# A change to a kernel

A Trainium2 kernel in Tile for eight cores. Each change is traced through the code before it is run; then its result is given, and at the end why.

## The inputs

From the reference program:

~~~python
kernel_name = 'mk_seq_preln_d1_jaxref_r8_403096'
~~~

The reference program's inputs, by name, type and shape, before any split over the cores:

~~~text
L0_attn_inputs: bfloat16 [8, 1024, 128]
L0_attn_ln_gamma: bfloat16 [128]
L0_attn_ln_beta: bfloat16 [128]
L0_attn_Wq: bfloat16 [16, 16]
L0_attn_bq: bfloat16 [16]
L0_attn_Wk: bfloat16 [16, 16]
L0_attn_bk: bfloat16 [16]
L0_attn_Wv: bfloat16 [16, 16]
L0_attn_bv: bfloat16 [16]
L0_attn_Wp: bfloat16 [16, 16]
L0_attn_u_bias: bfloat16 [8, 16]
L0_attn_v_bias: bfloat16 [8, 16]
L0_attn_Wo: bfloat16 [128, 128]
L0_attn_bo: bfloat16 [128]
L0_ffn_Wr1: bfloat16 [128, 64]
L0_ffn_br1: bfloat16 [64]
L0_ffn_ln_scale: bfloat16 [64]
L0_ffn_ln_bias: bfloat16 [64]
L0_ffn_Wr2: bfloat16 [64, 8]
L0_ffn_br2: bfloat16 [8]
L0_ffn_W1: bfloat16 [8, 128, 1024]
L0_ffn_b1: bfloat16 [8, 1024]
L0_ffn_W2: bfloat16 [8, 512, 128]
L0_ffn_b2: bfloat16 [8, 128]
~~~

## The kernel

This version passes the check below.

~~~python
import math
import numpy as np
import concourse.bass as bass
import concourse.tile as tile
from concourse import mybir
BF = mybir.dt.bfloat16
F32 = mybir.dt.float32
AF = mybir.ActivationFunctionType
OP = mybir.AluOpType
AX = mybir.AxisListType
S, E, H, DH, NT = 1024, 128, 8, 16, 8
NEX, FF = 8, 512
ISC = 1.0 / math.sqrt(128.0)
NPRE = 0
BOUND2 = 64.0 * 75.0 * 75.0
def input_shard_spec():
    return {"L0_attn_inputs": (("core_a", "core_b", "hbm"), None, None)}
def _consts():
    import ml_dtypes
    bf = ml_dtypes.bfloat16
    p = np.arange(128)
    h, c = p // 16, p % 16
    ident = np.eye(128)
    bd = (h[:, None] == h[None, :]).astype(float)
    P0 = np.zeros((128, 2, 128))
    P1 = np.zeros((128, 2, 128))
    P2 = np.zeros((128, 2, 128))
    for i in range(128):
        g, hl = divmod(h[i], 4)
        P0[i, g, 32 * hl + c[i]] = 1
        P1[i, g, 32 * hl + 16 + c[i]] = 1
        if c[i] % 2 == 1:
            P2[i, g, 32 * hl + 16 + c[i] - 1] = -1
        else:
            P2[i, g, 32 * hl + 16 + c[i] + 1] = 1
    selE = np.zeros((128, 4))
    for r in range(128):
        if r % 32 < 16:
            selE[r, r // 32] = 1
    emask = np.ones((128, 64))
    emask[127, 56:64] = 0
    sel8 = np.zeros((128, 8))
    sel8[p, h] = 1
    rep = np.zeros((128, 128))
    rep[c, p] = 1
    small = np.concatenate(
        [ident, bd, rep, P1.reshape(128, 256), P2.reshape(128, 256),
         -P2.reshape(128, 256), P0.reshape(128, 256), selE, emask, sel8], axis=1)
    offs = {}
    o = 0
    for n, w in [("ident", 128), ("bd", 128), ("rep", 128), ("P1", 256), ("P2", 256), ("P2n", 256), ("P0", 256),
                 ("selE", 4), ("emask", 64), ("sel8", 8)]:
        offs[n] = (o, w)
        o += w
    div = np.exp(np.arange(0, E, 2, dtype=np.float32) * np.float32(-math.log(10000.0) / E)).astype(np.float64)
    w = div[p // 2]
    n = np.arange(1026)
    C = np.cos(w[:, None] * n)
    Sn = np.sin(w[:, None] * n)
    PE = np.where((p % 2 == 0)[:, None], Sn, C)[:, :1024]
    trig = np.stack([C[:, 1023::-1], Sn[:, 1023::-1], C[:, 1:1025], Sn[:, 1:1025], PE])
    return small.astype(bf), offs, trig.astype(bf), ident.astype(np.float32)
def kernel(tc, ins, outs):
    nc = tc.nc
    out = outs[0][:, :, :]
    I = {k.replace("L0_attn_", "a_").replace("L0_ffn_", "f_"): v[(slice(None),) * len(v.shape)] for k, v in ins.items()}
    V, A, G, T, SY = nc.vector, nc.scalar, nc.gpsimd, nc.tensor, nc.sync
    small_np, offs, trig_np, id32_np = _consts()
    small_d = nc.inline_tensor(small_np, name="csmall")
    trig_d = nc.inline_tensor(trig_np, name="ctrig")
    id32_d = nc.inline_tensor(id32_np, name="cid32")
    from contextlib import ExitStack
    with ExitStack() as ctx:
        pool = ctx.enter_context(tc.sbuf_pool(name="pers", bufs=1))
        ps = ctx.enter_context(tc.psum_pool(name="ps", bufs=1))
        def sc(shape, dt=F32):
            return ps.tile(shape, dt, name="sc", tag="sc", bufs=3)
        def acc(shape, dt=F32):
            return ps.tile(shape, dt, name="acc", tag="acc", bufs=1)
        def cxt(shape, dt=F32):
            return ps.tile(shape, dt, name="cx", tag="cx", bufs=1)
        def t_(shape, dt, name):
            return pool.tile(shape, dt, name=name, tag=name)
        work = ctx.enter_context(tc.sbuf_pool(name="work", bufs=1))
        manual = ExitStack()
        manual.enter_context(tc.manual_schedule())
        x_sb = t_([128, NT, E], BF, "x_sb")
        xv = I["a_inputs"][0].rearrange("(h p t) e -> h p t e", h=2, p=128)
        cs = t_([128, small_np.shape[1]], BF, "cs")
        ws = t_([16, 4, 16], BF, "ws")
        rows = t_([6, 128], BF, "rows")
        eps = t_([128, 4], F32, "eps")
        G.memset(eps[:, 0:1], 1e-10)
        G.memset(eps[:, 1:2], 1.0)
        for hf in range(2):
            SY.dma_start(out=x_sb[:, 4 * hf:4 * hf + 4], in_=xv[hf])
        for i, k in ((3, "Wp"), (0, "Wq"), (1, "Wk"), (2, "Wv")):
            G.dma_start(out=ws[:, i], in_=I["a_" + k][:, :])
        SY.dma_start(out=cs[:, 0:384], in_=small_d[:, 0:384])
        junk = t_([128, 8], F32, "junk")
        A.activation(out=junk[:, 0:1], in_=eps[:, 1:2], func=AF.Sqrt)
        for i, k in enumerate(["ln_gamma", "ln_beta"]):
            SY.dma_start(out=rows[i:i + 1, :], in_=I["a_" + k].unsqueeze(0))
        for i, k in enumerate(["bq", "bk"]):
            A.dma_start(out=rows[4 + i:5 + i, :].rearrange("o (h d) -> o h d", h=8), in_=I["a_" + k].unsqueeze(0).unsqueeze(0).broadcast_to([1, 8, 16]))
        for i, k in enumerate(["u_bias", "v_bias"]):
            SY.dma_start(out=rows[2 + i:3 + i, :], in_=I["a_" + k].rearrange("h d -> (h d)").unsqueeze(0))
        trigs = [work.tile([128, 1024], BF, name="trig%d" % i, tag="gg", bufs=4) for i in range(4)] + [t_([128, 1024], BF, "trig4")]
        SY.dma_start(out=trigs[2][:], in_=trig_d[2])
        SY.dma_start(out=trigs[3][:], in_=trig_d[3])
        SY.dma_start(out=cs[:, 384:], in_=small_d[:, 384:])
        for i in (4, 0, 1):
            SY.dma_start(out=trigs[i][:], in_=trig_d[i])
        def con(n):
            o, w = offs[n]
            return cs[:, o:o + w]
        bvb = t_([128, 16], BF, "bvb")
        SY.dma_start(out=bvb[:], in_=I["a_bv"].partition_broadcast(128))
        bob = t_([128, 128], BF, "bob")
        SY.dma_start(out=bob[:], in_=I["a_bo"].partition_broadcast(128))
        big = pool.tile([128, 16384], BF, name="w1r", tag="big", bufs=1)
        w1 = big[:, 0:8192].rearrange("p (e f) -> p e f", e=NEX)
        SY.dma_start(out=w1, in_=I["f_W1"].rearrange("e d f -> d e f"))
        w1c = big[:, 8192:16384].rearrange("p (e f) -> p e f", e=NEX)
        SY.dma_start(out=w1c, in_=I["f_W1"][:, 0, :].partition_broadcast(128))
        wo = t_([128, 128], BF, "wo")
        SY.dma_start(out=wo[:], in_=I["a_Wo"][:, :])
        id32 = t_([128, 128], F32, "id32")
        SY.dma_start(out=id32[:], in_=id32_d[:, :])
        rb = t_([128, 64], BF, "rb")
        SY.dma_start(out=rb[:], in_=I["f_br1"].partition_broadcast(128))
        lncb = t_([128, 2], BF, "lncb")
        for i, k in enumerate(["ln_scale", "ln_bias"]):
            SY.dma_start(out=lncb[:, i:i + 1], in_=I["f_" + k].unsqueeze(1).unsqueeze(0).broadcast_to([2, 64, 1]))
        br2b = t_([128, 8], BF, "br2b")
        SY.dma_start(out=br2b[:], in_=I["f_br2"].partition_broadcast(128))
        wr1 = t_([128, 64], BF, "wr1")
        SY.dma_start(out=wr1[:], in_=I["f_Wr1"][:, :])
        wr2b = t_([128, 8], BF, "wr2b")
        for i in range(2):
            SY.dma_start(out=wr2b[64 * i:64 * i + 64, :], in_=I["f_Wr2"][:, :])
        b2s = t_([8, 128], BF, "b2s")
        SY.dma_start(out=b2s[:], in_=I["f_b2"][:, :])
        w2 = t_([128, NEX, 4, 128], BF, "w2")
        SY.dma_start(out=w2[:], in_=I["f_W2"].rearrange("e (c f) d -> f e c d", f=128))
        ident = con("ident")
        bd3 = con("bd").rearrange("p (h d) -> p h d", h=8)
        st0 = t_([128, NT, 6], F32, "st0")
        mv0 = t_([128, NT, 2], F32, "mv0")
        r0 = t_([128, NT], F32, "r0")
        nb0 = t_([128, NT], F32, "nb0")
        z = work.tile([128, 2048], BF, name="zq", tag="gT", bufs=3)[:, 0:1024].rearrange("p (t e) -> p t e", t=NT)
        xnT = t_([128, 1032], BF, "xnT")
        colf = t_([128, 8], F32, "colf")
        colb = t_([128, 3], BF, "colb")
        wbd = t_([128, 4, 8, 16], BF, "wbd")
        wpad = t_([128, 2, 8, 32], BF, "wpad")
        wrep = t_([128, 4, 16], BF, "wrep")
        wT = t_([128, 2, 128], BF, "wT")
        wqp = t_([128, 128], BF, "wqp")
        a = t_([128, 1032], BF, "a")
        tCA, tSA, tCB, tSB = [work.tile([128, 1032], BF, name=n, tag=n, bufs=1) for n in ("tCA", "tSA", "tCB", "tSB")]
        QA = t_([128, 2, 1024], BF, "QA")
        QB = t_([128, 2, 1024], BF, "QB")
        K = t_([128, 2, 1032], BF, "K")
        pbias = t_([128, 2, 2], F32, "pbias")
        Vt = t_([128, NT, 8, 32], BF, "Vt")
        Vs = t_([128, NT, 8, 16], BF, "Vs")
        Vd = pool.tile([128, 2, NT, 8, 32], BF, name="Vd", tag="wbc1", bufs=1)
        G.memset(wpad[:], 0.0)
        G.memset(xnT[:, 1024:1032], 0.0)
        G.memset(a[:, 1024:1032], 0.0)
        G.memset(tCB[:, 1024:1032], 0.0)
        G.memset(tSB[:, 1024:1032], 0.0)
        G.memset(K[:, :, 1024:1032], 0.0)
        G.memset(Vt[:, 0:3], 0.0)
        def ln_stats(src, t0, t1, st, mv):
            for t in range(t0, t1):
                V.bn_stats(out=st[:, t, :], in_=src[:, t, :])
            for t in range(t0, t1):
                V.bn_aggr(out=mv[:, t, :], in_=st[:, t, :])
        wr_ps = acc([128, 64])
        T.matmul(wr_ps[:], lhsT=con("rep")[0:16, :], rhs=ws[:].rearrange("p w d -> p (w d)"), start=True, stop=True)
        rw_ps = sc([128, 6], BF)
        T.transpose(rw_ps[:], rows[:], ident[0:6, 0:6])
        def sqrt_r0(hf):
            ts = slice(4 * hf, 4 * hf + 4)
            A.activation(out=r0[:, ts], in_=mv0[:, ts, 1], func=AF.Sqrt, scale=1.0 + 1e-5, bias=eps[:, 0:1])
        def scale_z(hf):
            ts = slice(4 * hf, 4 * hf + 4)
            V.reciprocal(out=r0[:, ts], in_=r0[:, ts])
            V.scalar_tensor_tensor(out=nb0[:, ts], in0=mv0[:, ts, 0], scalar=-1.0, in1=r0[:, ts], op0=OP.mult, op1=OP.mult)
            for t in range(4 * hf + 3, 4 * hf + 4):
                A.activation(out=z[:, t], in_=x_sb[:, t], func=AF.Identity, scale=r0[:, t:t + 1], bias=nb0[:, t:t + 1])
            for t in range(4 * hf, 4 * hf + 3):
                V.tensor_scalar(out=z[:, t], in0=x_sb[:, t], scalar1=mv0[:, t, 0:1], scalar2=r0[:, t:t + 1], op0=OP.subtract, op1=OP.mult)
        def trans_z(hf):
            zp = sc([128, 4, 128], BF)
            for t in range(4):
                T.transpose(zp[:, t], z[:, 4 * hf + t], ident)
            dst = xnT[:, 512 * hf:512 * hf + 512].rearrange("e (p t) -> e t p", t=4)
            if hf == 0:
                A.activation(out=dst, in_=zp[:], func=AF.Identity, scale=colf[:, 0:1], bias=colf[:, 1:2])
            else:
                V.tensor_scalar(out=dst, in0=zp[:], scalar1=colf[:, 0:1], scalar2=colf[:, 1:2], op0=OP.mult, op1=OP.add)
        ln_stats(x_sb, 0, 4, st0, mv0)
        sqrt_r0(0)
        ln_stats(x_sb, 4, 8, st0, mv0)
        A.activation(out=wrep[:], in_=wr_ps[:].rearrange("p (w d) -> p w d", w=4), func=AF.Copy)
        sqrt_r0(1)
        for dst, i in ((wbd[:, 3], 3), (wbd[:, 0], 0), (wpad[:, 0, :, 0:16], 0), (wpad[:, 1, :, 0:16], 1), (wbd[:, 2], 2)):
            G.tensor_tensor(out=dst, in0=bd3, in1=wrep[:, i, :].unsqueeze(1).broadcast_to([128, 8, 16]), op=OP.mult)
        G.memset(Vt[:, 3:8], 0.0)
        G.memset(Vd[64:128, 0], 0.0)
        G.memset(Vd[0:64, 1], 0.0)
        G.memset(Vt[:, :, :, 16:17], 1.0)
        scale_z(0)
        scale_z(1)
        V.tensor_copy(out=colf[:, 0:6], in_=rw_ps[:])
        V.tensor_tensor(out=colb[:, 2:3], in0=colf[:, 4:5], in1=colf[:, 3:4], op=OP.add)
        V.tensor_tensor(out=colb[:, 0:1], in0=colf[:, 4:5], in1=colf[:, 2:3], op=OP.add)
        V.tensor_copy(out=colb[:, 1:2], in_=colf[:, 5:6])
        wT_ps = sc([128, 2, 128], BF)
        for i in range(2):
            T.transpose(wT_ps[:, i], wbd[:, 3 - 3 * i].rearrange("p h d -> p (h d)"), ident)
        A.activation(out=wT[:], in_=wT_ps[:], func=AF.Copy)
        trans_z(0)
        wqp_ps = acc([128, 129])
        T.matmul(wqp_ps[:, 0:128], lhsT=wT[:, 1], rhs=wT[:, 0], start=True, stop=True, skip_group_check=True)
        T.matmul(wqp_ps[:, 128:129], lhsT=wT[:, 0], rhs=colb[:, 2:3], start=False, stop=True, skip_group_check=True)
        V.tensor_copy(out=wqp[:], in_=wqp_ps[:, 0:128])
        V.tensor_copy(out=colf[:, 7:8], in_=wqp_ps[:, 128:129])
        trans_z(1)
        H2 = [slice(0, 512), slice(512, 1024)]
        def P(n, g):
            return con(n)[:, 128 * g:128 * g + 128]
        def wg(i, g):
            return wpad[:, i, 4 * g:4 * g + 4].rearrange("p h d -> p (h d)")
        def projA(hf):
            ap_ = sc([128, 512])
            T.matmul(ap_[:], lhsT=wqp[:], rhs=xnT[:, H2[hf]], start=True, stop=True)
            A.activation(out=a[:, H2[hf]], in_=ap_[:], func=AF.Identity, bias=colf[:, 7:8])
        def mulB(sl):
            V.tensor_tensor(out=tCB[:, sl], in0=a[:, sl], in1=trigs[2][:, sl], op=OP.mult)
            V.tensor_tensor(out=tSB[:, sl], in0=a[:, sl], in1=trigs[3][:, sl], op=OP.mult)
        def mulA(hf):
            sl = H2[hf]
            G.tensor_tensor(out=tCA[:, sl], in0=a[:, sl], in1=trigs[0][:, sl], op=OP.mult)
            G.tensor_tensor(out=tSA[:, sl], in0=a[:, sl], in1=trigs[1][:, sl], op=OP.mult)
        def projK(g, hf, al=acc):
            sl = H2[hf]
            kp = al([128, 512])
            T.matmul(kp[:], lhsT=wg(1, g), rhs=xnT[:, sl], start=True, stop=False)
            T.matmul(kp[:], lhsT=P("P1", g), rhs=trigs[4][:, sl], start=False, stop=True)
            V.tensor_scalar(out=K[:, g, sl], in0=kp[:], scalar1=pbias[:, g, 1:2], scalar2=None, op0=OP.add)
        def projQ(g, A_, hf, al=acc):
            sl = H2[hf]
            qp = al([128, 512])
            rs = sl if A_ else slice(512 * hf + 1, 512 * hf + 513)
            T.matmul(qp[:], lhsT=wg(0, g), rhs=xnT[:, sl], start=True, stop=False)
            T.matmul(qp[:], lhsT=P("P1", g), rhs=(tCA if A_ else tCB)[:, rs], start=False, stop=False)
            T.matmul(qp[:], lhsT=P("P2" if A_ else "P2n", g), rhs=(tSA if A_ else tSB)[:, rs], start=False, stop=True)
            dst = (QA if A_ else QB)[:, g, sl]
            if al is acc:
                V.tensor_scalar(out=dst, in0=qp[:], scalar1=pbias[:, g, 0:1], scalar2=None, op0=OP.add)
            else:
                A.activation(out=dst, in_=qp[:], func=AF.Identity, bias=pbias[:, g, 0:1])
        projA(0)
        projA(1)
        A.activation(out=junk[:, 1:2], in_=a[:, 1023:1024], func=AF.Exp)
        mulA(0)
        pb_ps = acc([128, 2, 2])
        for g in range(2):
            T.matmul(pb_ps[:, g, :], lhsT=P("P0", g), rhs=colb[:, 0:2], start=(g == 0), stop=True, skip_group_check=True)
        mulB(H2[0])
        V.tensor_copy(out=pbias[:], in_=pb_ps[:])
        mulB(slice(512, 520))
        projK(0, 1, sc)
        projQ(0, False, 0, sc)
        projK(0, 0)
        mulA(1)
        wv = wbd[:, 2].rearrange("p h d -> p (h d)")
        bv4 = bvb[:].unsqueeze(1).broadcast_to([128, 32, 16])
        def copyV(hf):
            for h_ in range(2):
                r = slice(64 * h_, 64 * h_ + 64)
                V.tensor_copy(out=Vd[r, h_, 4 * hf:4 * hf + 4], in_=Vt[r, 4 * hf:4 * hf + 4])
        def projV(s, hfs=(0, 1)):
            for hf in hfs:
                vp = acc([128, 4, 128])
                for t in range(4):
                    if s == 0:
                        cl = xnT[:, 512 * hf + 128 * t:512 * hf + 128 * t + 128]
                    else:
                        cl = xnT[:, 512 * hf + t + 1:512 * hf + t + 510:4]
                    T.matmul(vp[:, t], lhsT=cl, rhs=wv, start=(t == 0), stop=True, skip_group_check=True)
                dst = Vt[:, 4 * hf:4 * hf + 4, :, 0:16] if s == 0 else Vs[:, 4 * hf:4 * hf + 4]
                V.tensor_tensor(out=dst.rearrange("p t h d -> p (t h) d"), in0=vp[:].rearrange("p t (h d) -> p (t h) d", h=8), in1=bv4, op=OP.add)
        prod = t_([128, 2, 1024], BF, "prod")
        zt = t_([128, 128], BF, "zt")
        G.memset(zt[:], 0.0)
        def keep_warm(cx, n):
            for _ in range(n):
                T.matmul(cx[:], lhsT=zt[:], rhs=cs[:, 0:512], start=False, stop=False, skip_group_check=True)
        Es = t_([128, NT, 8], F32, "Es")
        xbo = t_([128, NT, 128], F32, "xbo")
        x2 = t_([128, NT, 128], F32, "x2")
        sdp = {}
        def sd_prod(g):
            V.tensor_tensor(out=prod[:, g], in0=QA[:, g], in1=K[:, g, 1:1025], op=OP.mult)
        def sd_mm():
            ep = acc([128, NT, 8])
            sdp[0] = ep
            for t in range(NT):
                o = 512 * (t // 4) + t % 4
                for g in range(2):
                    T.matmul(ep[:, t, 4 * g:4 * g + 4], lhsT=prod[:, g, o:o + 509:4], rhs=con("selE"), start=(t == 0 and g == 0), stop=True, skip_group_check=True)
            A.activation(out=Es[:], in_=ep[:], func=AF.Exp, scale=ISC)
        def sd_mask():
            V.tensor_tensor(out=Es[:], in0=Es[:], in1=con("emask").rearrange("p (t h) -> p t h", t=NT), op=OP.mult)
        sqt = {}
        sqs = {}
        nrm = t_([128, 4], F32, "nrm")
        nr1 = t_([1, 4], F32, "nr1")
        flag = t_([1, 1], mybir.dt.int32, "flag")
        def bound_sq(i):
            src = [a[:, 0:1024], QA[:, 0], QA[:, 1], K[:, 0, 0:1024], K[:, 1, 0:1024]][i]
            if i // 2 not in sqt:
                sqt[i // 2] = work.tile([128, 2048], BF, name="sq", tag="gT", bufs=3)
            sqs[i] = sqt[i // 2][:, 1024 * (i % 2):1024 * (i % 2) + 1024]
            V.tensor_tensor(out=sqs[i], in0=src, in1=src, op=OP.mult)
        bps = {}
        def bound_mm():
            bp = acc([128, 3, 8, 8])
            for t in range(NT):
                for i in range(5):
                    o = ((i + 1) // 2, 4 * ((i + 1) % 2)) if i else (0, 0)
                    w = 4 if i else 8
                    T.matmul(bp[:, o[0], t, o[1]:o[1] + w], lhsT=sqs[i][:, 128 * t:128 * t + 128], rhs=con("selE") if i else con("sel8"),
                             start=(t == 0 and i == 0), stop=True, skip_group_check=True)
            V.tensor_reduce(out=nrm[:, 0:3], in_=bp[:].rearrange("p i t h -> p i (t h)"), op=OP.max, axis=AX.X)
        def bound_fin():
            np_ = acc([1, 3, 128])
            for i in range(3):
                T.transpose(np_[:, i], nrm[:, i:i + 1], id32[:])
            V.tensor_reduce(out=nr1[:, 0:3], in_=np_[:], op=OP.max, axis=AX.X)
            V.tensor_tensor(out=nr1[:, 1:2], in0=nr1[:, 1:2], in1=nr1[:, 2:3], op=OP.mult)
            V.scalar_tensor_tensor(out=nr1[:, 3:4], in0=nr1[:, 0:1], scalar=8.0, in1=nr1[:, 1:2], op0=OP.mult, op1=OP.add)
            V.tensor_scalar(out=flag[:], in0=nr1[:, 3:4], scalar1=BOUND2, scalar2=None, op0=OP.is_le)
        w1p = t_([128, NEX, 2 * FF], BF, "w1p")
        def prep_w1(e, j):
            sl_ = slice(512 * j, 512 * j + 512)
            G.tensor_tensor(out=w1p[:, e, sl_], in0=w1[:, e, sl_], in1=w1c[:, e, sl_], op=OP.subtract)
            if j == 1:
                SY.dma_start(out=w1p[0:1, e], in_=I["f_b1"][e:e + 1, :])
        def segs_of(qf, kt):
            d = kt - 4 * qf
            if d < 0:
                return [(0, 128, QA, 0, 512)]
            if d > 3:
                return [(0, 128, QB, 0, 512)]
            b = 128 * d
            sg = [(0, 64, QB, 0, b)] if d else []
            return sg + [(64, 64, QB, 0, b + 64), (0, 64, QA, b, 512 - b), (64, 64, QA, b + 64, 448 - b)]
        pts = {}
        def score_mm(qf, g, kt):
            q0 = 512 * qf
            sps = {pr: sc([128, 2, 512]) for pr in range(2)}
            seen = set()
            for k0, kn, Qx, qo, w in segs_of(qf, kt):
                for pr in range(2):
                    for j in range(2):
                        rr = slice(64 * pr + 32 * j, 64 * pr + 32 * j + 32)
                        T.matmul(sps[pr][k0:k0 + kn, j, qo:qo + w], lhsT=K[rr, g, 128 * kt + k0:128 * kt + k0 + kn], rhs=Qx[rr, g, q0 + qo:q0 + qo + w],
                                 start=k0 not in seen, stop=True, skip_group_check=True)
                seen.add(k0)
            return sps
        def score_exp(qf, g, kt, pr, sp):
            pt_ = work.tile([128, 1032], BF, name="pt", tag="pt", bufs=8)
            pt = pt_[:, 0:1024].rearrange("p (j q) -> p j q", j=2)
            A.activation(out=pt, in_=sp[:], func=AF.Exp, scale=ISC)
            d = kt - 4 * qf
            qc = 128 * d - 1
            if 0 <= qc < 512:
                G.memset(pt[0:1, :, qc:qc + 1], 0.0)
            if 0 <= d < 4:
                for h_ in range(2):
                    bl = pt[64 * h_:64 * h_ + 64, :, 128 * d + 64 * h_:128 * d + 64 * h_ + 64]
                    G.affine_select(out=bl, in_=bl, pattern=[[0, 2], [1, 64]], compare_op=OP.is_ge, fill=0.0, base=0, channel_multiplier=-1)
                G.memset(pt[64:65, :, 128 * d + 63:128 * d + 64], 0.0)
            pts[qf, g, kt, 2 * pr] = pt[:, 0]
            pts[qf, g, kt, 2 * pr + 1] = pt[:, 1]
        def diag_mm(qf, g, pr):
            sx = sc([128, 2, 512])
            for t in range(4):
                for h_ in range(2):
                    for j in range(2):
                        rr = slice(64 * pr + 32 * j, 64 * pr + 32 * j + 32)
                        o = 512 * qf + 128 * t + 64 * h_
                        T.matmul(sx[64 * h_:64 * h_ + 64, j, 64 * t:64 * t + 64], lhsT=K[rr, g, o:o + 64], rhs=QB[rr, g, o:o + 64], start=(t == 0), stop=True, skip_group_check=True)
            return sx
        def diag_exp(qf, g, pr, sx):
            pt = work.tile([128, 2, 256], BF, name="ptd", tag="ptd", bufs=4)
            A.activation(out=pt[:], in_=sx[:, :, 0:256], func=AF.Exp, scale=ISC)
            for h_ in range(2):
                bl = pt[64 * h_:64 * h_ + 64].rearrange("p j (t q) -> p (j t) q", t=4)
                G.affine_select(out=bl, in_=bl, pattern=[[0, 8], [-1, 64]], compare_op=OP.is_ge, fill=0.0, base=-2, channel_multiplier=1)
            for j in range(2):
                pts[qf, g, "d", 2 * pr + j] = pt[:, j]
        cxs = {}
        cTs = {}
        def pv(qf, g, u, first, last):
            if first:
                cxs[qf, g] = cxt([128, 512])
            cx = cxs[qf, g]
            if u == "d":
                sgl = [(Vd[:, h_, 4 * qf + t], 64 * t, 128 * t + 64 * h_, 64) for t in range(4) for h_ in range(2)]
            else:
                sgl = [(Vt[:, u], 0, 0, 512)]
            for si, (vt, po, qo, w) in enumerate(sgl):
                for hl in range(4):
                    T.matmul(cx[32 * hl:32 * hl + 32, qo:qo + w], lhsT=vt[:, 4 * g + hl, :], rhs=pts[qf, g, u, hl][:, po:po + w],
                             start=(first and si == 0), stop=last, skip_group_check=True)
            if last:
                if g == 0:
                    cTs[qf] = work.tile([128, 2, 512], BF, name="cT", tag="cT", bufs=2)
                V.tensor_copy(out=cTs[qf][:, g], in_=cx[:])
        def copy(hf, out, in_):
            if hf:
                A.activation(out=out, in_=in_, func=AF.Copy)
            else:
                V.tensor_copy(out=out, in_=in_)
        cnT = [t_([128, 4, 128], BF, "cnT%d" % i) for i in range(2)]
        evs = [t_([128, 4, 8, 16], F32, "ev%d" % i) for i in range(2)]
        def sd_ev(qf):
            ts = slice(4 * qf, 4 * qf + 4)
            ev = evs[qf]
            G.tensor_tensor(out=ev[:].rearrange("p t h d -> p (t h) d"), in0=Vs[:, ts].rearrange("p t h d -> p (t h) d"),
                            in1=Es[:, ts].rearrange("p t h -> p (t h)").unsqueeze(2).broadcast_to([128, 32, 16]), op=OP.mult)
        def post_a(qf):
            for _ in post_ag(qf):
                pass
        def post_ag(qf):
            cT = cTs[qf]
            ts = slice(4 * qf, 4 * qf + 4)
            ev = evs[qf]
            ctp = acc([128, 4, 8, 32], BF)
            for t in range(4):
                for g in range(2):
                    T.transpose(ctp[:, t, 4 * g:4 * g + 4].rearrange("p h d -> p (h d)"), cT[:, g, t:t + 509:4], ident)
            den = work.tile([128, 4, 8], F32, name="den", tag="den", bufs=2)
            V.tensor_tensor(out=den[:], in0=ctp[:, :, :, 16], in1=Es[:, ts], op=OP.add)
            V.reciprocal(out=den[:], in_=den[:])
            V.tensor_tensor(out=ev[:].rearrange("p t h d -> p (t h) d"), in0=ctp[:, :, :, 0:16].rearrange("p t h d -> p (t h) d"),
                            in1=ev[:].rearrange("p t h d -> p (t h) d"), op=OP.add)
            cn = work.tile([128, 4, 128], BF, name="cn", tag="cn", bufs=2)
            V.tensor_tensor(out=cn[:].rearrange("p t (h d) -> p (t h) d", h=8), in0=ev[:].rearrange("p t h d -> p (t h) d"),
                            in1=den[:].rearrange("p t h -> p (t h)").unsqueeze(2).broadcast_to([128, 32, 16]), op=OP.mult)
            yield
            cnp = acc([128, 4, 128], BF)
            for t in range(4):
                T.transpose(cnp[:, t], cn[:, t], ident)
            copy(qf, cnT[qf][:], cnp[:])
        mhalf = t_([128, 64], F32, "mhalf")
        G.memset(mhalf[:], -0.5)
        wr1f = t_([128, 64], F32, "wr1f")
        wr2 = t_([128, 2, 8], F32, "wr2")
        wr2g = t_([128, 2, 8], F32, "wr2g")
        lnc = t_([128, 2], F32, "lnc")
        def late_prep():
            V.tensor_copy(out=wr1f[:], in_=wr1[:])
            V.memset(wr2[:], 0.0)
            for i in range(2):
                V.tensor_scalar(out=wr2[64 * i:64 * i + 64, i], in0=wr2b[64 * i:64 * i + 64, :], scalar1=0.5, scalar2=None, op0=OP.mult)
            V.tensor_scalar(out=wr2g[:], in0=wr2[:], scalar1=2.0, scalar2=None, op0=OP.mult)
            V.tensor_copy(out=lnc[:], in_=lncb[:])
        zT1 = [t_([128, 512], BF, "zT1_%d" % i) for i in range(2)]
        wTs = [t_([8, 512], BF, "wTs_%d" % i) for i in range(2)]
        wdr = [nc.dram_tensor("wdr%d" % i, [8, 512], BF) for i in range(2)]
        wbc = [t_([128, 8, 512], BF, "wbc0"), None]
        def rt(n, shape, dt=F32):
            return work.tile(shape, dt, name=n, tag=n, bufs=1)
        def rsqrt4(dst, src, e):
            V.tensor_scalar(out=dst, in0=src, scalar1=e, scalar2=None, op0=OP.add)
            G.tensor_tensor(out=dst, in0=dst, in1=mhalf[:, 0:4], op=OP.pow)
        def post_b(hf):
            ts = slice(4 * hf, 4 * hf + 4)
            op_ = acc([128, 4, 128])
            for t in range(4):
                T.matmul(op_[:, t], lhsT=cnT[hf][:, t], rhs=wo[:], start=(t == 0), stop=True, skip_group_check=True)
            V.tensor_tensor(out=x2[:, ts], in0=op_[:], in1=xbo[:, ts], op=OP.add)
        def router(hf):
            for _ in router_g(hf):
                pass
        def router_g(hf):
            st2, mv2, r2 = rt("st2", [128, 4, 6]), rt("mv2", [128, 4, 2]), rt("r2", [128, 4])
            z2 = rt("z2", [128, 4, 128])
            xh = x2[:, 4 * hf:4 * hf + 4]
            ln_stats(xh, 0, 4, st2, mv2)
            rsqrt4(r2[:], mv2[:, :, 1], 1e-5)
            yield
            for t in range(4):
                V.tensor_scalar(out=z2[:, t], in0=xh[:, t], scalar1=mv2[:, t, 0:1], scalar2=r2[:, t:t + 1], op0=OP.subtract, op1=OP.mult)
            yield
            zp = acc([128, 4, 128])
            for t in range(4):
                T.transpose(zp[:, t], z2[:, t], id32[:])
            zf = rt("zf", [128, 4, 128])
            copy(hf, zf[:], zp[:])
            V.tensor_copy(out=zT1[hf][:], in_=zf[:].rearrange("p a b -> p (a b)"))
            G.memset(zT1[hf][0:1, :], 1.0)
            yield
            hp = acc([128, 4, 64])
            for t in range(4):
                T.matmul(hp[:, t], lhsT=zf[:, t], rhs=wr1f[:], start=(t == 0), stop=True, skip_group_check=True)
            hs = rt("hs", [128, 4, 64])
            V.tensor_tensor(out=hs[:], in0=hp[:], in1=rb[:].unsqueeze(1).broadcast_to([128, 4, 64]), op=OP.add)
            st3, mv3, r3 = rt("st3", [128, 4, 6]), rt("mv3", [128, 4, 2]), rt("r3", [128, 4])
            ln_stats(hs, 0, 4, st3, mv3)
            rsqrt4(r3[:], mv3[:, :, 1], 1e-6)
            yield
            for t in range(4):
                V.tensor_scalar(out=hs[:, t], in0=hs[:, t], scalar1=mv3[:, t, 0:1], scalar2=r3[:, t:t + 1], op0=OP.subtract, op1=OP.mult)
            yield
            gp = acc([128, 2, 128])
            for t in range(2):
                T.transpose(gp[:, t], hs[:, 2 * t:2 * t + 2].rearrange("p a b -> p (a b)"), id32[:])
            gTr = rt("gTr", [128, 2, 128])
            if hf:
                A.activation(out=gTr[:], in_=gp[:], func=AF.Gelu_apprx_tanh, scale=lnc[:, 0:1], bias=lnc[:, 1:2])
            else:
                h3 = rt("h3", [128, 2, 128])
                V.tensor_scalar(out=gTr[:], in0=gp[:], scalar1=lnc[:, 0:1], scalar2=lnc[:, 1:2], op0=OP.mult, op1=OP.add)
                V.tensor_tensor(out=h3[:], in0=gTr[:], in1=gTr[:], op=OP.mult)
                V.tensor_scalar(out=h3[:], in0=h3[:], scalar1=0.7978845608028654 * 0.044715, scalar2=0.7978845608028654, op0=OP.mult, op1=OP.add)
                V.tensor_tensor(out=h3[:], in0=h3[:], in1=gTr[:], op=OP.mult)
                yield
                A.activation(out=h3[:], in_=h3[:], func=AF.Tanh)
                yield
                V.scalar_tensor_tensor(out=gTr[:], in0=h3[:], scalar=1.0, in1=gTr[:], op0=OP.add, op1=OP.mult)
            yield
            lp = acc([128, 4, 8])
            for t in range(2):
                T.matmul(lp[:, 2 * t:2 * t + 2], lhsT=gTr[:, t], rhs=(wr2g if hf else wr2)[:], start=(t == 0), stop=True, skip_group_check=True)
            lg, top = rt("lg", [128, 4, 8]), rt("top", [128, 4, 8])
            V.tensor_tensor(out=lg[:], in0=lp[:], in1=br2b[:].unsqueeze(1).broadcast_to([128, 4, 8]), op=OP.add)
            for t in range(4):
                V.max(out=top[:, t], in_=lg[:, t])
            dm = rt("dm", [128, 4, 2])
            V.tensor_tensor(out=dm[:, :, 0], in0=top[:, :, 0], in1=top[:, :, 1], op=OP.subtract)
            yield
            A.activation(out=dm[:, :, 0], in_=dm[:, :, 0], func=AF.Tanh, scale=0.5)
            yield
            V.tensor_scalar(out=dm[:, :, 1], in0=dm[:, :, 0], scalar1=-0.5, scalar2=0.5, op0=OP.mult, op1=OP.add)
            V.tensor_scalar(out=dm[:, :, 0], in0=dm[:, :, 0], scalar1=0.5, scalar2=0.5, op0=OP.mult, op1=OP.add)
            m1, m2 = rt("m1", [128, 4, 8]), rt("m2", [128, 4, 8])
            for m, k in ((m1, 0), (m2, 1)):
                V.tensor_tensor(out=m[:], in0=lg[:], in1=top[:, :, k:k + 1].broadcast_to([128, 4, 8]), op=OP.is_equal)
                V.tensor_tensor(out=m[:], in0=m[:], in1=dm[:, :, k:k + 1].broadcast_to([128, 4, 8]), op=OP.mult)
            V.tensor_tensor(out=m1[:], in0=m1[:], in1=m2[:], op=OP.add)
            yield
            wp_ = acc([8, 4, 128])
            for t in range(4):
                T.transpose(wp_[:, t], m1[:, t], id32[:])
            copy(hf, wTs[hf][:], wp_[:].rearrange("p a b -> p (a b)"))
            SY.dma_start(out=wdr[hf][:, :], in_=wTs[hf][:])
            for e0, e1 in ((0, 2), (2, 8)):
                SY.dma_start(out=wbc[hf][:, e0:e1], in_=wdr[hf][e0:e1, :].partition_broadcast(128))
        ze = {}
        groups = [(0, 0, 512), (1, 0, 256), (1, 256, 128), (1, 384, 128)]
        def gate(gi, e):
            hf, c0, w = groups[gi]
            z = work.tile([128, 512], BF, name="ze", tag="ze", bufs=5)[:, 0:w]
            if e < (1, 3, 0, 0)[gi]:
                gp = acc([128, 512])
                T.matmul(gp[:, 0:w], lhsT=ident[0:8, e:e + 1].broadcast_to([8, 128]), rhs=wTs[hf][:, c0:c0 + w], start=True, stop=True)
                V.tensor_tensor(out=z, in0=gp[:, 0:w], in1=zT1[hf][:, c0:c0 + w], op=OP.mult)
            else:
                G.tensor_tensor(out=z, in0=wbc[hf][:, e, c0:c0 + w], in1=zT1[hf][:, c0:c0 + w], op=OP.mult)
            ze[gi, e] = z
        hxt = pool.tile([128, 16384], BF, name="hx", tag="big", bufs=1)
        hx = hxt[:, 0:8192].rearrange("p (e c q) -> p e c q", e=4, c=4)
        def pre(e, c):
            xp = acc([128, 512])
            T.matmul(xp[:], lhsT=w1p[:, e, 512 + 128 * c:640 + 128 * c], rhs=zT1[0][:], start=True, stop=True)
            V.tensor_copy(out=hx[:, e, c], in_=xp[:])
        ys = {}
        def second(gi, e, gT):
            hf, c0, w = groups[gi]
            for t in range(w // 128):
                for c in range(4):
                    T.matmul(ys[gi][:, t], lhsT=gT[:, c, 128 * t:128 * t + 128], rhs=w2[:, e, c], start=False, stop=(e == NEX - 1 and c == 3), skip_group_check=True)
        def begin(gi):
            hf, c0, w = groups[gi]
            ys[gi] = (acc if gi == 2 else cxt)([128, w // 128, 128])
            for t in range(w // 128):
                T.matmul(ys[gi][:, t], lhsT=wTs[hf][:, c0 + 128 * t:c0 + 128 * t + 128], rhs=b2s[:], start=(t == 0), stop=False, skip_group_check=True)
        def expert(gi, e, mid):
            hf, c0, w = groups[gi]
            n = min(1024 // w, 4)
            if (gi, e) not in ze:
                gate(gi, e)
            if w > 128:
                gT = work.tile([128, 2048], BF, name="gT", tag="gT", bufs=3)[:, 0:4 * w]
            else:
                gT = work.tile([128, 2, 256], BF, name="gTs", tag="ptd", bufs=4)[:].rearrange("p a b -> p (a b)")
            gT = gT.rearrange("p (c q) -> p c q", c=4)
            for cc in range(4 // n):
                both = sc([128, 2, 512]) if w == 128 else None
                def first(j0, rhs):
                    xg = both[:, 0 if j0 else 1] if both is not None else sc([128, 1024])[:]
                    for j in range(n):
                        c = n * cc + j
                        T.matmul(xg[:, w * j:w * j + w], lhsT=w1p[:, e, j0 + 128 * c:j0 + 128 * c + 128], rhs=rhs, start=(w * j % 512 == 0), stop=True, skip_group_check=True)
                    return xg
                if gi == 0 and e < NPRE:
                    xg = hx[:, e, n * cc:n * cc + n].rearrange("p c q -> p (c q)")
                else:
                    xg = first(512, zT1[hf][:, c0:c0 + w])
                gg = work.tile([128, 1024], BF, name="gg", tag="gg", bufs=4)
                gg = gg[:, 0:n * w]
                xl = first(0, ze[gi, e]) if both is not None else None
                A.activation(out=gg, in_=xg, func=AF.Gelu_apprx_tanh)
                if xl is None:
                    xl = first(0, ze[gi, e])
                if gi == 0 and cc == 1:
                    xb = work.tile([128, 1032], BF, name="xb", tag="pt", bufs=8)[:, 0:1024]
                    A.activation(out=xb, in_=xl, func=AF.Copy)
                    xl = xb
                mid(cc)
                V.tensor_tensor(out=gT[:, n * cc:n * cc + n].rearrange("p c q -> p (c q)"), in0=xl, in1=gg, op=OP.mult)
            return gT
        mine = t_([128, NT * 128], BF, "mine")
        every = [hxt[:, 8192 + 8 * 512 * hf + 8 * c0:8192 + 8 * 512 * hf + 8 * c0 + 8 * w].rearrange("p (r f) -> p r f", r=8) for hf, c0, w in groups]
        def finish(gi):
            hf, c0, w = groups[gi]
            sl = slice(512 * hf + c0, 512 * hf + c0 + w)
            t0, t1 = c0 // 128, (c0 + w) // 128
            V.tensor_tensor(out=mine[:, sl].rearrange("p (t e) -> p t e", e=128), in0=ys[gi][:], in1=x2[:, 4 * hf + t0:4 * hf + t1], op=OP.add)
            with tc.collective(replica_groups=[list(range(8))], shared_outs=[every[gi]], sems=1) as cc:
                (recv,) = cc.sems
                cc.remote_dma_broadcast_einops(every[gi], mine[:, sl], remote_sem=recv, repeat="R p f -> S p R f")
                cc.wait_inc(recv, 16, acquire=[every[gi]])
            SY.dma_start(out=out.rearrange("r (h p t) e -> h p r t e", h=2, p=128)[hf][:, :, t0:t1].rearrange("p r t e -> p r (t e)"), in_=every[gi])
        units = []
        for qf in range(2):
            for g in range(2):
                kts = [4, 5, 6, 7, 0, 1, 2, 3] if qf == 0 else [0, 1, 2, 3, 4, 5, 6, 7]
                for i, kt in enumerate(kts):
                    units.append((qf, g, kt, i))
        if True:
            w1l = [(prep_w1, (i // 2, i % 2)) for i in range(16)]
            def xbo_():
                G.tensor_tensor(out=xbo[:], in0=x_sb[:], in1=bob[:].unsqueeze(1).broadcast_to([128, NT, 128]), op=OP.add)
            half0 = {0: (projQ, (0, True, 0)), 1: (projV, (0, (1,))), 2: (projV, (0, (0,))), 3: (projK, (1, 1)), 4: (projQ, (1, False, 0)), 5: (projK, (1, 0)),
                     6: (projQ, (1, True, 0)), 7: (projQ, (0, True, 1)), 8: (projQ, (1, True, 1)), 9: (projQ, (0, False, 1)), 10: (projQ, (1, False, 1)),
                     11: (projV, (1, (0,))), 12: (projV, (1, (1,))), 13: (sd_mm, ()), 14: (bound_mm, ()), 16: (bound_fin, ())}
            dve0 = {4: (copyV, (0,)), 18: (copyV, (1,)), 1: (mulB, (slice(520, 1024),)), 2: (xbo_, ()), 3: (bound_sq, (0,)), 6: (bound_sq, (3,)), 7: (sd_prod, (0,)), 8: (bound_sq, (1,)),
                    9: (bound_sq, (4,)), 10: (sd_prod, (1,)), 11: (bound_sq, (2,)), 12: (late_prep, ()), 14: (sd_mask, ()), 15: (sd_ev, (0,)), 20: (sd_ev, (1,))}
            pre_l = [(e, c) for e in range(NPRE) for c in range(4)]
            def stage0():
                yield from post_ag(0)
                yield
                post_b(0)
                yield from router_g(0)
            chain = None
            zready = wready = False
            steps = 0
            pend = []
            for n, (qf, g, kt, i) in enumerate(units):
                sps = score_mm(qf, g, kt)
                for pr in range(2):
                    score_exp(qf, g, kt, pr, sps[pr])
                if i in (2, 5):
                    diag_exp(qf, g, i // 4, diag_mm(qf, g, i // 4))
                while len(pend) > 1:
                    pv(*pend.pop(0))
                if n >= 28:
                    keep_warm(cxs[qf, g], 2)
                pend.append((qf, g, kt, i == 0, False))
                if i == 7:
                    pend.insert(len(pend) - 1, (qf, g, "d", False, False))
                    pend[-1] = (qf, g, kt, False, True)
                if n == 18:
                    chain = stage0()
                if chain is not None and next(chain, "end") == "end":
                    chain = None
                    wready = True
                if 4 <= n and w1l:
                    f, args = w1l.pop(0)
                    f(*args)
                for d in (half0, dve0):
                    if n in d:
                        f, args = d.pop(n)
                        f(*args)
                if n >= 24:
                    for _ in range(-(-len(pre_l) // (32 - n))):
                        if pre_l:
                            pre(*pre_l.pop(0))
            while pend:
                pv(*pend.pop(0))
            for a_ in pre_l:
                pre(*a_)
            if chain is not None:
                for _ in chain:
                    pass
            assert not half0 and not dve0 and not w1l
        manual.close()
        rv = nc.values_load(flag[0:1, 0:1], min_val=0, max_val=1)
        with tc.If(rv < 1, label="rowmax"):
            MM = hxt[:, 0:2048].bitcast(mybir.dt.int16)
            DD = hxt[:, 2048:4096].bitcast(mybir.dt.int16)
            G.memset(MM, 1)
            G.memset(DD, 0)
            G.affine_select(out=MM, in_=MM, pattern=[[1, 2048]], compare_op=OP.is_gt, fill=0, base=-1024, channel_multiplier=-1)
            G.affine_select(out=DD, in_=DD, pattern=[[1, 2048]], compare_op=OP.not_equal, fill=1, base=-1025, channel_multiplier=-1)
            cnf = hxt[:, 4096:6144]
            G.memset(cnf, 0.0)
            G.memset(cnf.rearrange("p (t h d) -> p t h d", t=8, h=8)[:, :, :, 16:17], 1.0)
            G.memset(Es[:], 0.0)
            pb = hxt[:, 6144:7168]
            pT = hxt[:, 7168:8192].rearrange("p (k q) -> p k q", k=8)
            km = hxt[:, 8192:9216]
            hm = t_([128, 4], F32, "hm")
            mx = t_([128, 4], F32, "mx")
            sSt = work.tile([128, 2048], BF, name="sS", tag="gT", bufs=3)
            sS = sSt[:].bitcast(F32)
            QAf, QBf, Kf, prodf = [v[:].rearrange("p g q -> p (g q)") for v in (QA, QB, K, prod)]
            Vf = Vt[:].rearrange("p t h d -> p t (h d)")
            V.tensor_reduce(out=hm[:], in_=con("ident").rearrange("p (h d) -> p h d", h=4), op=OP.add, axis=AX.X)
            with tc.For_i(0, 2, 1) as g:
                with tc.For_i(0, 4, 1) as hl:
                    V.tensor_scalar(out=km, in0=Kf[:, bass.ds(g * 1032, 1024)], scalar1=hm[:, bass.ds(hl, 1)], scalar2=None, op0=OP.mult)
                    with tc.For_i(0, 8, 1) as qt:
                        cp = acc([128, 4])
                        T.matmul(cp[:], lhsT=prodf[:, bass.ds(g * 1024 + qt * 128, 128)], rhs=con("selE"), start=True, stop=True)
                        sA, sB = sc([128, 1024]), sc([128, 1024])
                        for tl, Qx in ((sA, QAf), (sB, QBf)):
                            for sl in H2:
                                T.matmul(tl[:, sl], lhsT=Qx[:, bass.ds(g * 1024 + qt * 128, 128)], rhs=km[:, sl], start=True, stop=True)
                        V.tensor_copy(out=mx[:, 2:3], in_=cp[:, bass.ds(hl, 1)])
                        V.tensor_copy(out=sS, in_=sA[:])
                        V.copy_predicated(out=sS, mask=MM[:, bass.ds(1024 - qt * 128, 1024)], data=sB[:])
                        V.copy_predicated(out=sS, mask=DD[:, bass.ds(1024 - qt * 128, 1024)], data=mx[:, 2:3].broadcast_to([128, 1024]))
                        V.tensor_reduce(out=mx[:, 0:1], in_=sS, op=OP.max, axis=AX.X)
                        V.tensor_scalar(out=mx[:, 0:1], in0=mx[:, 0:1], scalar1=-ISC, scalar2=None, op0=OP.mult)
                        A.activation(out=pb, in_=sS, func=AF.Exp, scale=ISC, bias=mx[:, 0:1], accum_out=mx[:, 1:2])
                        V.reciprocal(out=mx[:, 1:2], in_=mx[:, 1:2])
                        pp = acc([128, 8, 128], BF)
                        for kt in range(8):
                            T.transpose(pp[:, kt], pb[:, 128 * kt:128 * kt + 128], ident)
                        V.tensor_copy(out=pT, in_=pp[:])
                        co = acc([128, 16])
                        for kt in range(8):
                            T.matmul(co[:], lhsT=pT[:, kt], rhs=Vf[:, kt, bass.ds(g * 128 + hl * 32, 16)], start=(kt == 0), stop=(kt == 7))
                        V.tensor_scalar(out=cnf[:, bass.ds(qt * 256 + g * 128 + hl * 32, 16)], in0=co[:], scalar1=mx[:, 1:2], scalar2=None, op0=OP.mult)
            for hf in range(2):
                cp2 = acc([128, 2, 4, 128], BF)
                for g in range(2):
                    for t in range(4):
                        o = 256 * (4 * hf + t) + 128 * g
                        T.transpose(cp2[:, g, t], cnf[:, o:o + 128], ident)
                V.tensor_copy(out=cTs[hf][:].rearrange("p g q -> p (g q)"), in_=cp2[:].rearrange("p g t q -> p (g t q)"))
            sd_ev(0)
            sd_ev(1)
            post_a(0)
            post_b(0)
            router(0)
            for e in range(NPRE):
                for c in range(4):
                    pre(e, c)
        manual.enter_context(tc.manual_schedule())
        A.activation(out=junk[0:1, 3:4], in_=cTs[1][0:1, 0, 0:1], func=AF.Gelu_apprx_tanh)
        def stage1():
            yield from post_ag(1)
            yield
            post_b(1)
            yield from router_g(1)
        wbc[1] = pool.tile([128, 8, 512], BF, name="wbc1", tag="wbc1", bufs=1)
        chain = stage1()
        prev = []
        todo = [(gi, e) for gi in range(len(groups)) for e in range(NEX)]
        def flush():
            p = prev.pop(0)
            if p[1] == 0:
                begin(p[0])
            second(*p)
            if p[1] == NEX - 1:
                finish(p[0])
        for k, (gi, e) in enumerate(todo):
            if gi == 1 and e == 0:
                for _ in chain:
                    pass
            def mid(cc):
                for d in (1, 2):
                    if cc == 0 and k + d < len(todo) and (todo[k + d][0] > 0) == (gi > 0) and todo[k + d] not in ze and (d == 1 or (gi == 0 and e) or gi > 1 or (gi == 1 and e > 0)):
                        gate(*todo[k + d])
                if gi == 0 and (e or cc):
                    next(chain, None)
            gT = expert(gi, e, mid)
            while len(prev) > (0, 1, 3, 3)[gi]:
                flush()
            prev.append((gi, e, gT))
        while prev:
            flush()
        manual.close()
~~~

## The check

Each version is built for the chip and then run in the instruction-level simulator with its race detector on. The run must end, and the outputs must be finite and agree with the reference within bounds. A version can fail by a data race, a semaphore race, a deadlock, NaN or inf, wrong values, a read of memory that it has not written, or a refusal by the build. The simulator fills memory that was never written with NaN and refuses most reads of bytes that still belong to an earlier tile. Tile gives a tile its slot at its first write; tiles of one tag take their slots in the order in which the code first writes them, while other ready work may be reordered; a deadlock over slots is found when the kernel is built. The race detector takes semaphore waits and drains, with what follows from them, as order. Queue order serves between TensorE's matmuls and transposes, except in the row-tile case below; on another engine it does not order a compute instruction's write after an earlier compute instruction's read, whatever the distance. It also counts as data races, when nothing orders them, two engines on one PSUM bank and 32-partition quadrant, reads included; two matmuls from different row tiles of one tiling mode into one bank and quadrant; and two Pool instructions in which different Q7 cores both read or both write the same 16 partitions, the cores being counted from each operand's start partition. A wait on an engine's compute instruction covers its earlier compute instructions. Most reads of SBUF or PSUM bytes last written under another tensor's name are refused, padding included.

## Change 1, to the kernel above

~~~diff
--- before.py
+++ after.py
@@ -413,13 +413,15 @@
             if first:
                 cxs[qf, g] = cxt([128, 512])
             cx = cxs[qf, g]
-            if u == "d":
+            hls = range(4)
+            if u in ("d0", "d1"):
+                hls = range(2 * int(u[1]), 2 * int(u[1]) + 2)
                 sgl = [(Vd[:, h_, 4 * qf + t], 64 * t, 128 * t + 64 * h_, 64) for t in range(4) for h_ in range(2)]
             else:
                 sgl = [(Vt[:, u], 0, 0, 512)]
             for si, (vt, po, qo, w) in enumerate(sgl):
-                for hl in range(4):
-                    T.matmul(cx[32 * hl:32 * hl + 32, qo:qo + w], lhsT=vt[:, 4 * g + hl, :], rhs=pts[qf, g, u, hl][:, po:po + w],
+                for hl in hls:
+                    T.matmul(cx[32 * hl:32 * hl + 32, qo:qo + w], lhsT=vt[:, 4 * g + hl, :], rhs=pts[qf, g, u[0] if hls != range(4) else u, hl][:, po:po + w],
                              start=(first and si == 0), stop=last, skip_group_check=True)
             if last:
                 if g == 0:
@@ -654,8 +656,8 @@
                 G.tensor_tensor(out=xbo[:], in0=x_sb[:], in1=bob[:].unsqueeze(1).broadcast_to([128, NT, 128]), op=OP.add)
             half0 = {0: (projQ, (0, True, 0)), 1: (projV, (0, (1,))), 2: (projV, (0, (0,))), 3: (projK, (1, 1)), 4: (projQ, (1, False, 0)), 5: (projK, (1, 0)),
                      6: (projQ, (1, True, 0)), 7: (projQ, (0, True, 1)), 8: (projQ, (1, True, 1)), 9: (projQ, (0, False, 1)), 10: (projQ, (1, False, 1)),
-                     11: (projV, (1, (0,))), 12: (projV, (1, (1,))), 13: (sd_mm, ()), 14: (bound_mm, ()), 16: (bound_fin, ())}
-            dve0 = {4: (copyV, (0,)), 18: (copyV, (1,)), 1: (mulB, (slice(520, 1024),)), 2: (xbo_, ()), 3: (bound_sq, (0,)), 6: (bound_sq, (3,)), 7: (sd_prod, (0,)), 8: (bound_sq, (1,)),
+                     11: (projV, (1, (0,))), 12: (projV, (1, (1,))), 13: (sd_mm, ()), 14: (bound_mm, ()), 17: (bound_fin, ())}
+            dve0 = {3: (copyV, (0,)), 18: (copyV, (1,)), 1: (mulB, (slice(520, 1024),)), 2: (xbo_, ()), 4: (bound_sq, (0,)), 6: (bound_sq, (3,)), 7: (sd_prod, (0,)), 8: (bound_sq, (1,)),
                     9: (bound_sq, (4,)), 10: (sd_prod, (1,)), 11: (bound_sq, (2,)), 12: (late_prep, ()), 14: (sd_mask, ()), 15: (sd_ev, (0,)), 20: (sd_ev, (1,))}
             pre_l = [(e, c) for e in range(NPRE) for c in range(4)]
             def stage0():
@@ -678,8 +680,9 @@
                 if n >= 28:
                     keep_warm(cxs[qf, g], 2)
                 pend.append((qf, g, kt, i == 0, False))
+                if i in (4, 7):
+                    pv(qf, g, "d%d" % (i // 5), False, False)
                 if i == 7:
-                    pend.insert(len(pend) - 1, (qf, g, "d", False, False))
                     pend[-1] = (qf, g, kt, False, True)
                 if n == 18:
                     chain = stage0()
~~~

### Trace

1. The diff, in order.
 - `pv`: the single `"d"` unit becomes `"d0"` and `"d1"`. `hls` narrows to heads 0..1 or 2..3, and the `pts` key uses `u[0]` for those. Buffers touched by the changed matmul: `cx` (one PSUM bank), `Vd`, `Vt`, and the `pt` and `ptd` tiles.
 - `half0`: `bound_fin` goes from unit 16 to 17 (tag `acc`, `nrm`, `nr1`, `flag`).
 - `dve0`: `copyV(0)` goes from 4 to 3 (`Vt` to `Vd`), and `bound_sq(0)` from 3 to 4 (tag `gT`).
 - Main loop: at i = 4 and i = 7 `pv(qf, g, "d%d" % (i // 5), False, False)` is called directly. The `pend.insert` of `"d"` goes away.

2. Key arithmetic. i = 4 gives 4 // 5 = 0, so `"d0"`; i = 7 gives 1, so `"d1"`. `"d0"` gives `range(0, 2)` and `"d1"` gives `range(2, 4)`.
 For an integer `u`, `u in ("d0", "d1")` is False, `hls` stays `range(4)`, and `hls != range(4)` is False because ranges compare by content. So `u[0]` is never evaluated on an integer and the key is `u`. For `"d0"` the key is `(qf, g, "d", 0 or 1)`, which `diag_exp` fills with `pts[qf, g, "d", 2 * pr + j]`.
 Does any caller still pass plain `"d"`? The only one was the removed `insert`.

3. Are the diagonal probabilities there in time? `if i in (2, 5): diag_exp(qf, g, i // 4, ...)` gives pr = 0 at i = 2 and pr = 1 at i = 5. `"d0"` at i = 4 reads heads 0 and 1, written at i = 2. `"d1"` at i = 7 reads heads 2 and 3, written at i = 5. Both `affine_select` calls on each tile come before the `pts` entries are set, so TensorE's reads depend on the masked data through Tile's tracking. No missing key and no unmasked read results.

4. Does `cxs[qf, g]` exist, with its first write done, at i = 4? Group (0,0):
 - n = 0: `pend` empty, then [0].
 - n = 1: length 1, nothing popped, then [0, 1].
 - n = 2: pops kt-unit 0 with first = True, which creates `cxs[0, 0]` and issues `start=True` on heads 0..3 over columns 0..511.
 - n = 3: pops unit 1.
 - n = 4: pops unit 2, appends unit 4, then `"d0"` runs.
 A later group, (0,1): at n = 8 `pend` is [6, 7last]; unit 6 is popped and unit 8 appended. At n = 9 unit 7last is popped, which copies `cx` into `cT`. At n = 10 the new `cx` tile is first written. `"d0"` at n = 12 finds it. The pattern repeats at n = 20 and 28.
 The single `cx` slot is released by the copy at n = 9, before the first write at n = 10 in program order, so no slot cycle forms.

5. Does accumulation hold with halves issued apart? The Trainium skill's PSUM page states that a matmul without `first_mm` adds where the written bit is set, and that bits are per quadrant and column. The first unit set all 512 columns in all four quadrants. `"d0"` writes `cx[32 * hl:32 * hl + 32, ...]` for hl 0, 1, and `"d1"` for hl 2, 3, all with `start=False`. Each pair covers 4 × 2 spans of 64 columns, together 512. Every head gets its diagonal once, so the sums differ only in addition order.
 All these matmuls contract over 128 partitions, hence one row tile; only the column tile changes with head. They do not put different row tiles into one bank.

6. Is the final copy still after all contributions? For n = 7 the order is pop 5, `pv d1`, then `pend` = [6, 7last]. `V.tensor_copy(out=cTs[qf][:, g], in_=cx[:])` follows unit 7last in program order, and `d1` precedes that. At the loop's end `while pend` drains [6, 7last]. At n = 28 `keep_warm` adds products of the zero tile `zt` to an existing `cx`, which changes nothing.

7. `Vd`, the most exposed operand. Formerly the diagonal was consumed at n = 8; now `"d0"` runs at n = 4, ahead of that unit's `half0`/`dve0` calls. With `copyV(0)` left at 4 the read would have come first. It is at 3 now. Its source `Vt[r, 0:4]`: columns 0..15 by `projV(0, (0,))` at n = 2, column 16 and padding by the `G.memset` calls before the loop. The other halves of `Vd` come from `G.memset(Vd[64:128, 0], 0.0)` and `G.memset(Vd[0:64, 1], 0.0)`. At n = 4 TensorE reads `Vd[:, h_, 0..3]`, all written.
 For qf = 1, `"d0"` at n = 20 reads t = 4..7, and `copyV(1)` sits at 18, with `Vt[:, 4:8]` from n = 1. These too are complete, with cross-engine waits from Tile.

8. Could the earlier read deadlock? At n = 4 TensorE waits on DVE's `copyV(0)`, which follows `projK(1, 1)`'s evacuation at n = 3, whose matmuls TensorE issued at n = 3. Every dependency points backward in program order. `ptd` has four slots: tile 5, first written at n = 18, reuses tile 1, last read at n = 4. The tag gains slack. `Vd` shares `wbc1` with `wbc[1]`; its last read moves from the tail to n = 31, still before that tile's write.

9. `bound_sq(0)` at 4: it reads `a[:, 0:1024]`, which nothing rewrites, and makes `sqt[0]` before `sqt[1]` at n = 6, keeping the first-write order on `gT`. Its reader `bound_mm` is at 14. No dict key is duplicated: 3 and 4 simply swap.

10. `bound_fin` at 17: reads `nrm` from 14, writes `flag`, read only by `values_load` after `manual.close()`. Its `acc` tile is read by the DVE reduce before `post_ag(0)` takes `acc` at n = 18. The earlier pop at n = 17 finishes (0,1) with `cx`, not `acc`. The final assert on empty `half0`/`dve0` holds, since 17 lies in 0..31.

11. Weighing. The riskiest new access is TensorE's read of `Vd[:, h_, 0..3]` at n = 4, closed by `3: (copyV, (0,))` together with `projV` at 2. Next is `cx` with `start=False`, closed by the first unit's pop at i = 2. No new operand kind, shape or size appears. The forecast is that the version should pass.

Verdict before the run: it passes the check (chance of passing: 94 in 100).

### Result

The version passed the check.

## Why change 1 passed

A near version read memory that it had not written, or went out of bounds:

~~~text
concourse.bass_interp.WorkerFailure: Worker process crashed during simulation: 1 (exit code 1), 2 (exit code 1), 3 (exit code 1), 4 (exit code 1), 5 (exit code 1), 6 (exit code 1), 7 (exit code 1), 8 (exit code 1)
Worker 1 raised RuntimeError: Attempt to read data for sbuf tensor Vd_189 (id: 53) accessed memory that's partially uninitialized
(The other workers' errors are in this exception's `raised`, and on stderr.)
~~~

From that version to this one:

~~~diff
--- before.py
+++ after.py
@@ -658,5 +658,5 @@
                      6: (projQ, (1, True, 0)), 7: (projQ, (0, True, 1)), 8: (projQ, (1, True, 1)), 9: (projQ, (0, False, 1)), 10: (projQ, (1, False, 1)),
                      11: (projV, (1, (0,))), 12: (projV, (1, (1,))), 13: (sd_mm, ()), 14: (bound_mm, ()), 17: (bound_fin, ())}
-            dve0 = {4: (copyV, (0,)), 18: (copyV, (1,)), 1: (mulB, (slice(520, 1024),)), 2: (xbo_, ()), 3: (bound_sq, (0,)), 6: (bound_sq, (3,)), 7: (sd_prod, (0,)), 8: (bound_sq, (1,)),
+            dve0 = {3: (copyV, (0,)), 18: (copyV, (1,)), 1: (mulB, (slice(520, 1024),)), 2: (xbo_, ()), 4: (bound_sq, (0,)), 6: (bound_sq, (3,)), 7: (sd_prod, (0,)), 8: (bound_sq, (1,)),
                     9: (bound_sq, (4,)), 10: (sd_prod, (1,)), 11: (bound_sq, (2,)), 12: (late_prep, ()), 14: (sd_mask, ()), 15: (sd_ev, (0,)), 20: (sd_ev, (1,))}
             pre_l = [(e, c) for e in range(NPRE) for c in range(4)]
~~~

The most exposed read is the early diagonal product. At unit n = 4, `pv(qf, g, "d%d" % (i // 5), False, False)` runs inside the loop body ahead of `for d in (half0, dve0):`, so its reads of `Vd` for t = 0..3 precede anything scheduled for unit 4. Earlier the diagonal waited in `pend` and was issued at n = 8.

`3: (copyV, (0,))` keeps it right: `copyV(0)` is issued one unit earlier, after `projV` has filled its source `Vt` at n = 2. The two `G.memset` calls on `Vd` fill the complementary halves. The same holds later: `18: (copyV, (1,))` precedes the read of t = 4..7 at n = 20.

The near version had `4: (copyV, (0,))`. At n = 4 the memset halves were written and the copied halves were not, which fits "partially uninitialized" for `Vd_189`. The message does not name the read, but only the `"d0"` and `"d1"` calls of `pv` read `Vd`, and of these only `"d0"` at n = 4 comes ahead of the `copyV` that fills what it reads. The deciding rule is the check's: under Tile, memory that a matmul reads must be written before it is read in program order. Tile's waits follow earlier writes in the code; a write issued afterwards cannot protect this read.

The `bound_fin` move does not bear on this: `flag` is read only after the loop.

On a chip. No chip run of this version is shown, and a pass in the simulator leaves that open.

The trace in hindsight. The forecast was right. Step 7 decided it: it noted that `"d0"` runs ahead of that unit's table calls and that "With `copyV(0)` left at 4 the read would have come first", which is the near version's fault. The consumption of the diagonal at n = 8 before the change, the first write of each `cx` at the third unit of its group, the eight spans of 64 columns and the reuse of the first `ptd` tile at n = 18 all recount. The passing run settles the slot-order question of step 8 for this version. No step rested on left-out lines.

To carry over. When a consumer is taken out of a delayed queue and called directly in an unrolled loop, check within the same iteration whether the table that issues its producer runs before or after the new call.
